# Re-placement of the first MLP layer's accumulators over the PSUM banks, with the matching waits, and a new order for the one-hot picks and transposes in the later phase

A Trainium2 kernel in raw Bass, reviewed for correctness before it was run.

## The reference

~~~python
import numpy as np
import jax
import jax.numpy as jnp
def _softmax(x, axis=-1):
    return jax.nn.softmax(x, axis=axis)
def _gelu(x):
    return jax.nn.gelu(x, approximate=True)
def _silu(x):
    return jax.nn.silu(x)
def _sigmoid(x):
    return jax.nn.sigmoid(x)
def _layernorm(x, axis=-1, eps=1e-05):
    m = jnp.mean(x, axis=axis, keepdims=True)
    v = jnp.var(x, axis=axis, keepdims=True)
    return (x - m) / jnp.sqrt(v + eps)
def _scatter_add(tgt, idx, src, axis=0):
    return tgt.at[idx].add(src)
def _segment_sum(src, seg, n):
    return jax.ops.segment_sum(src, seg, n)
kernel_name = 'mk_dlrm_tower_d1_rec_r8_fac55b'
def setup_inputs(seed: int=0):
    np.random.seed(seed)
    _w = jnp.asarray
    def _rec_inputs():
        import jax
        import jax.numpy as jnp
        _tk = jax.random.key(seed)
        ids = jnp.stack([jax.random.randint(jax.random.fold_in(_tk, 200 + f), (512,), 0, v, jnp.int32) for f, v in enumerate([12500, 1250, 125000, 1250, 12500, 12500, 1000, 1250, 1250, 1250, 12500, 1250, 1000, 1000, 1250, 12500, 1250, 1000, 12500, 1250, 1000, 1250, 1000, 1250, 1000, 12500])], axis=1)
        tbl_0 = 0.05 * jax.random.normal(jax.random.fold_in(_tk, 500 + 0), (12500, 128), jnp.float32)
        tbl_1 = 0.05 * jax.random.normal(jax.random.fold_in(_tk, 500 + 1), (1250, 128), jnp.float32)
        tbl_2 = 0.05 * jax.random.normal(jax.random.fold_in(_tk, 500 + 2), (125000, 128), jnp.float32)
        tbl_3 = 0.05 * jax.random.normal(jax.random.fold_in(_tk, 500 + 3), (1250, 128), jnp.float32)
        tbl_4 = 0.05 * jax.random.normal(jax.random.fold_in(_tk, 500 + 4), (12500, 128), jnp.float32)
        tbl_5 = 0.05 * jax.random.normal(jax.random.fold_in(_tk, 500 + 5), (12500, 128), jnp.float32)
        tbl_6 = 0.05 * jax.random.normal(jax.random.fold_in(_tk, 500 + 6), (1000, 128), jnp.float32)
        tbl_7 = 0.05 * jax.random.normal(jax.random.fold_in(_tk, 500 + 7), (1250, 128), jnp.float32)
        tbl_8 = 0.05 * jax.random.normal(jax.random.fold_in(_tk, 500 + 8), (1250, 128), jnp.float32)
        tbl_9 = 0.05 * jax.random.normal(jax.random.fold_in(_tk, 500 + 9), (1250, 128), jnp.float32)
        tbl_10 = 0.05 * jax.random.normal(jax.random.fold_in(_tk, 500 + 10), (12500, 128), jnp.float32)
        tbl_11 = 0.05 * jax.random.normal(jax.random.fold_in(_tk, 500 + 11), (1250, 128), jnp.float32)
        tbl_12 = 0.05 * jax.random.normal(jax.random.fold_in(_tk, 500 + 12), (1000, 128), jnp.float32)
        tbl_13 = 0.05 * jax.random.normal(jax.random.fold_in(_tk, 500 + 13), (1000, 128), jnp.float32)
        tbl_14 = 0.05 * jax.random.normal(jax.random.fold_in(_tk, 500 + 14), (1250, 128), jnp.float32)
        tbl_15 = 0.05 * jax.random.normal(jax.random.fold_in(_tk, 500 + 15), (12500, 128), jnp.float32)
        tbl_16 = 0.05 * jax.random.normal(jax.random.fold_in(_tk, 500 + 16), (1250, 128), jnp.float32)
        tbl_17 = 0.05 * jax.random.normal(jax.random.fold_in(_tk, 500 + 17), (1000, 128), jnp.float32)
        tbl_18 = 0.05 * jax.random.normal(jax.random.fold_in(_tk, 500 + 18), (12500, 128), jnp.float32)
        tbl_19 = 0.05 * jax.random.normal(jax.random.fold_in(_tk, 500 + 19), (1250, 128), jnp.float32)
        tbl_20 = 0.05 * jax.random.normal(jax.random.fold_in(_tk, 500 + 20), (1000, 128), jnp.float32)
        tbl_21 = 0.05 * jax.random.normal(jax.random.fold_in(_tk, 500 + 21), (1250, 128), jnp.float32)
        tbl_22 = 0.05 * jax.random.normal(jax.random.fold_in(_tk, 500 + 22), (1000, 128), jnp.float32)
        tbl_23 = 0.05 * jax.random.normal(jax.random.fold_in(_tk, 500 + 23), (1250, 128), jnp.float32)
        tbl_24 = 0.05 * jax.random.normal(jax.random.fold_in(_tk, 500 + 24), (1000, 128), jnp.float32)
        tbl_25 = 0.05 * jax.random.normal(jax.random.fold_in(_tk, 500 + 25), (12500, 128), jnp.float32)
        _rk = jax.random.fold_in(_tk, 7)
        r_dense_features = -0.000520686 + 1.00062 * jax.random.normal(jax.random.fold_in(_rk, 101), (512, 128), jnp.float32)
        W_top1 = 0.0405887 * jax.random.normal(jax.random.fold_in(_tk, 801), (607, 512), jnp.float32)
        W_top2 = 0.0441942 * jax.random.normal(jax.random.fold_in(_tk, 802), (512, 256), jnp.float32)
        W_top3 = 0.0625 * jax.random.normal(jax.random.fold_in(_tk, 803), (256, 1), jnp.float32)
        b_top1 = jnp.zeros((512,), jnp.float32)
        b_top2 = jnp.zeros((256,), jnp.float32)
        return (r_dense_features, ids, tbl_0, tbl_1, tbl_2, tbl_3, tbl_4, tbl_5, tbl_6, tbl_7, tbl_8, tbl_9, tbl_10, tbl_11, tbl_12, tbl_13, tbl_14, tbl_15, tbl_16, tbl_17, tbl_18, tbl_19, tbl_20, tbl_21, tbl_22, tbl_23, tbl_24, tbl_25, W_top1, b_top1, W_top2, b_top2, W_top3)
    r_dense_features, ids, tbl_0, tbl_1, tbl_2, tbl_3, tbl_4, tbl_5, tbl_6, tbl_7, tbl_8, tbl_9, tbl_10, tbl_11, tbl_12, tbl_13, tbl_14, tbl_15, tbl_16, tbl_17, tbl_18, tbl_19, tbl_20, tbl_21, tbl_22, tbl_23, tbl_24, tbl_25, W_top1, b_top1, W_top2, b_top2, W_top3 = _rec_inputs()
    def _L0_rec_setup():
        import jax, jax.numpy as jnp
        import numpy as np
        F = 26
        N = F + 1
        _TRIU_I, _TRIU_J = np.triu_indices(N, k=1)
        key = jax.random.key(seed)
        k1, k2 = jax.random.split(key)
        B, D = (2048, 128)
        dense_features = jax.random.normal(k1, (B, D), dtype=jnp.float32)
        sparse_features = jax.random.normal(k2, (B, F, D), dtype=jnp.float32)
        return {'dense_features': dense_features, 'sparse_features': sparse_features}
    _L0_rec_all = _L0_rec_setup()
    _L0_rec_in = {k: v for k, v in _L0_rec_all.items() if k in ()}
    del _L0_rec_all
    return {'r_dense_features': r_dense_features, 'ids': ids, 'tbl_0': tbl_0, 'tbl_1': tbl_1, 'tbl_2': tbl_2, 'tbl_3': tbl_3, 'tbl_4': tbl_4, 'tbl_5': tbl_5, 'tbl_6': tbl_6, 'tbl_7': tbl_7, 'tbl_8': tbl_8, 'tbl_9': tbl_9, 'tbl_10': tbl_10, 'tbl_11': tbl_11, 'tbl_12': tbl_12, 'tbl_13': tbl_13, 'tbl_14': tbl_14, 'tbl_15': tbl_15, 'tbl_16': tbl_16, 'tbl_17': tbl_17, 'tbl_18': tbl_18, 'tbl_19': tbl_19, 'tbl_20': tbl_20, 'tbl_21': tbl_21, 'tbl_22': tbl_22, 'tbl_23': tbl_23, 'tbl_24': tbl_24, 'tbl_25': tbl_25, 'W_top1': W_top1, 'b_top1': b_top1, 'W_top2': W_top2, 'b_top2': b_top2, 'W_top3': W_top3}
def reference(r_dense_features, ids, tbl_0, tbl_1, tbl_2, tbl_3, tbl_4, tbl_5, tbl_6, tbl_7, tbl_8, tbl_9, tbl_10, tbl_11, tbl_12, tbl_13, tbl_14, tbl_15, tbl_16, tbl_17, tbl_18, tbl_19, tbl_20, tbl_21, tbl_22, tbl_23, tbl_24, tbl_25, W_top1, b_top1, W_top2, b_top2, W_top3):
    import jax
    import jax.numpy as jnp
    def _L0_rec_ref(dense_features, sparse_features):
        import jax, jax.numpy as jnp
        import numpy as np
        F = 26
        N = F + 1
        _TRIU_I, _TRIU_J = np.triu_indices(N, k=1)
        combined = jnp.concatenate([dense_features[:, None, :], sparse_features], axis=1)
        interactions = jnp.einsum('bnd,bmd->bnm', combined, combined)
        interactions_flat = interactions[:, _TRIU_I, _TRIU_J]
        return jnp.concatenate([dense_features, interactions_flat], axis=1)
    e = jnp.stack([tbl_0[ids[:, 0]], tbl_1[ids[:, 1]], tbl_2[ids[:, 2]], tbl_3[ids[:, 3]], tbl_4[ids[:, 4]], tbl_5[ids[:, 5]], tbl_6[ids[:, 6]], tbl_7[ids[:, 7]], tbl_8[ids[:, 8]], tbl_9[ids[:, 9]], tbl_10[ids[:, 10]], tbl_11[ids[:, 11]], tbl_12[ids[:, 12]], tbl_13[ids[:, 13]], tbl_14[ids[:, 14]], tbl_15[ids[:, 15]], tbl_16[ids[:, 16]], tbl_17[ids[:, 17]], tbl_18[ids[:, 18]], tbl_19[ids[:, 19]], tbl_20[ids[:, 20]], tbl_21[ids[:, 21]], tbl_22[ids[:, 22]], tbl_23[ids[:, 23]], tbl_24[ids[:, 24]], tbl_25[ids[:, 25]]], axis=1)
    z = _L0_rec_ref(r_dense_features, e)
    z = z.reshape(z.shape[0], -1)
    h = jnp.concatenate([z, r_dense_features], axis=1)
    h = jnp.maximum(h @ W_top1 + b_top1, 0.0)
    h = jnp.maximum(h @ W_top2 + b_top2, 0.0)
    y = h @ W_top3
    return y
_drawn_inputs = setup_inputs
def setup_inputs(seed=0):
    import zlib
    import numpy as np
    out = dict(_drawn_inputs(seed))
    spreads = {'b_top1': (0.0, 0.1), 'b_top2': (0.0, 0.1)}
    factors = {}
    for name, (base, spread) in spreads.items():
        noise = np.random.default_rng([zlib.crc32(name.encode()), seed]).standard_normal(out[name].shape)
        drawn = base * np.exp(spread * noise) if base else spread * noise
        out[name] = jnp.asarray(drawn.astype(out[name].dtype))
    for name, factor in factors.items():
        out[name] = (out[name] * factor).astype(out[name].dtype)
    return out
~~~

## The kernel before

This version passed the check below.

~~~python
from contextlib import ExitStack
import concourse.bass as bass
from concourse import mybir
P = 128
ALU = mybir.AluOpType
ACT = mybir.ActivationFunctionType
F32 = mybir.dt.float32
F32R = mybir.dt.float32r
I32 = mybir.dt.int32
Q = 4
QP = P // Q
LINE = 4
SAMPLES = 4
SLOT = P
PARTS = 4
CHUNKS = 8
DVE_CHUNKS = (3, 6)
PICKED = (5, 7)
SPREAD = 4
RAW = 2
def dlrm_tower(nc, dense, ids, ids_by_table, tables, W1, b1, W2, b2, W3, out):
    B, D = dense.shape
    F = len(tables)
    N = F + 1
    H1 = W1.shape[1]
    H2 = W2.shape[1]
    TILES = B // P
    M1, M2 = H1 // P, H2 // P
    GROUPS = P // SAMPLES // PARTS
    HB = P // PARTS
    fit = [f for f in range(F) if tables[f].shape[0] <= CHUNKS * P and tables[f].shape[0] % CHUNKS == 0]
    A0, A = PICKED
    picked = fit[-A0:] + fit[-A:-A0]
    K = tables[picked[0]].shape[0] // CHUNKS
    assert all(tables[f].shape[0] == K * CHUNKS for f in picked)
    gathered_tables = [[f for f in range(F) if f not in picked[:n]] for n in PICKED]
    lines = []
    for t in range(TILES):
        features = [0] + [1 + f for f in gathered_tables[t * 2 // TILES]]
        lines += [(t, features[i:i + LINE]) for i in range(0, len(features), LINE)]
    def lines_of(tiles):
        return sum(t < tiles for t, _ in lines)
    COPIES = 2
    AT = COPIES
    COLS = N - 1
    T4 = (COLS - COPIES) // Q
    assert D == P and N + COPIES <= QP and T4 * Q == COLS - COPIES
    assert W1.shape[0] == 2 * D + N * (N - 1) // 2
    def first_pair_row(j):
        return D + j * N - j * (j + 1) // 2
    def runs(features):
        found, i = [], 0
        while i < len(features):
            step = features[i + 1] - features[i] if i + 1 < len(features) else 1
            n = 1
            while i + n < len(features) and features[i + n] == features[i] + n * step:
                n += 1
            if n == 2 and step > 1 and i + 2 < len(features):
                n, step = 1, 1
            found.append((i, features[i], step, n))
            i += n
        return found
    HALF = B // 2
    picks = [(0, a) for a in range(A0)] + [(1, a) for a in range(A)]
    splits = {i: a for i, (h, a) in enumerate(picks) if h == 0 or a >= A0}
    EARLY = A0 + 2
    def first_phase():
        line = 0
        for i in range(EARLY):
            yield "pick", i
            if i in (0, 1, 3, 4):
                yield "turn", line
                line += 1
        while line < lines_of(1):
            yield "turn", line
            line += 1
    def later_phases():
        line, pick = lines_of(1), EARLY
        for t in range(TILES):
            parts = [("interact", PARTS * t + i) for i in range(PARTS)]
            before = [("layer3", t - 1)] if t else []
            after = [("layer3", t)] if t == TILES - 1 else []
            work = [parts[0], *before, "pick", "turn", parts[1], "pick", parts[2], "pick", "turn", parts[3],
                    "turn", ("layer1_low", t), "turn", ("layer1_high", t), "turn", "turn", ("layer2", t), *after]
            for w in work:
                if w == "pick":
                    if pick < len(picks) and (t > 0 or pick not in splits):
                        yield "pick", pick
                        pick += 1
                elif w == "turn":
                    if line < min(lines_of(t + 2), len(lines)):
                        yield "turn", line
                        line += 1
                else:
                    yield w
            assert line == min(lines_of(t + 2), len(lines))
    order = [*first_phase(), *later_phases()]
    def before(what, work):
        return sum(w == what for w, _ in order[:order.index(work)])
    pick_copied_by = ["dve" if i % 2 == 0 else "act" for i in range(len(picks))]
    with ExitStack() as ctx:
        def sb(name, shape, dt=F32):
            return ctx.enter_context(nc.sbuf_tensor(name, shape, dt))
        def psum(name, shape):
            return ctx.enter_context(nc.psum_tensor(name, shape, F32))
        def sem(name):
            return ctx.enter_context(nc.semaphore(name))
        ids_sb = sb("ids_sb", [P, TILES, F], I32)
        ids_spread = sb("ids_spread", [P, SPREAD, HALF], I32)
        dense_sb = sb("dense_sb", [P, TILES, D])
        rows = sb("rows", [P, 2, F - A0, D])
        raw = sb("raw", [K, RAW, CHUNKS, D])
        high = sb("high", [K, A, CHUNKS, D], F32R)
        low = sb("low", [K, A, CHUNKS, D], F32R)
        onehot = sb("onehot", [K, 2, CHUNKS, HALF], F32R)
        row_of = sb("row_of", [K, CHUNKS])
        minus_row_of = sb("minus_row_of", [K, CHUNKS])
        turned = sb("turned", [P, TILES, P, QP])
        pairs = sb("pairs", [P, T4, P])
        ident = sb("ident", [P, P])
        zeros = sb("zeros", [P, H1])
        w_pairs = sb("w_pairs", [P, T4, H1])
        w_dense = sb("w_dense", [P, 2, H1])
        w2 = sb("w2", [P, M1, H2])
        w3 = sb("w3", [P, M2])
        bias1 = sb("bias1", [P, M1])
        bias2 = sb("bias2", [P, M2])
        h1 = sb("h1", [P, M1, P])
        h2 = sb("h2", [P, M2, P])
        y = sb("y", [1, B])
        ps_turn = [psum(f"ps_turn{i}", [P, LINE, P]) for i in range(2)]
        ps_pairs = [psum(f"ps_pairs{i}", [P, GROUPS, SLOT]) for i in range(2)]
        ps_mlp = [psum(f"ps_mlp{i}", [P, LINE, P]) for i in range(2)]
        ps_picked = [ps[:, 0:HALF // P, :] for ps in ps_mlp]
        ids0_loaded = sem("ids0_loaded")
        ids_loaded = sem("ids_loaded")
        dense_loaded = sem("dense_loaded")
        ident_zeroed = sem("ident_zeroed")
        constants_ready = sem("constants_ready")
        zeros_ready = sem("zeros_ready")
        gathered = [sem(f"gathered_{k}") for k in range(len(lines))]
        raw_loaded = [sem(f"raw_loaded_{i}") for i in range(RAW)]
        w_pairs_zeroed = sem("w_pairs_zeroed")
        w_pairs_loaded = sem("w_pairs_loaded")
        w_dense_loaded = sem("w_dense_loaded")
        w_dense_summed = sem("w_dense_summed")
        w2_loaded = sem("w2_loaded")
        small_loaded = sem("small_loaded")
        pads_zeroed = sem("pads_zeroed")
        ids_ready = [sem(f"ids_ready_{i}") for i in range(SPREAD)]
        high_ready = sem("high_ready")
        low_ready = sem("low_ready")
        onehot_dve = sem("onehot_dve")
        distance_act = sem("distance_act")
        onehot_act = sem("onehot_act")
        picked_ps = sem("picked_ps")
        picked_act = sem("picked_act")
        picked_dve = sem("picked_dve")
        turned_ps = sem("turned_ps")
        turned_sb = sem("turned_sb")
        pairs_ps = sem("pairs_ps")
        step0_act = sem("step0_act")
        step0_dve = sem("step0_dve")
        pairs_act = sem("pairs_act")
        pairs_dve = sem("pairs_dve")
        h1_ps = sem("h1_ps")
        h1_act = sem("h1_act")
        h1_dve = sem("h1_dve")
        h2_ps = sem("h2_ps")
        h2_act = sem("h2_act")
        h2_dve = sem("h2_dve")
        y_ps = sem("y_ps")
        y_ready = sem("y_ready")
        y_stored = sem("y_stored")
        def wait_picks(eng, n):
            for who, copied in (("act", picked_act), ("dve", picked_dve)):
                if who in pick_copied_by[:n]:
                    eng.wait_ge(copied, pick_copied_by[:n].count(who))
        def copy_turned(copy, k):
            t, features = lines[k]
            for i, f, step, n in runs(features):
                last = copy(turned[:, t, :, AT + f:AT + f + step * (n - 1) + 1:step],
                            ps_turn[k % 2][:, i:i + n, :].rearrange("d n b -> d b n"))
            for c in range(COPIES):
                f = N - COPIES + c
                if f in features:
                    last = copy(turned[:, t, :, c], ps_turn[k % 2][:, features.index(f), :])
            return last
        def copy_picked(copy, i):
            h, a = picks[i]
            f = 1 + picked[a]
            tiles = slice(h * HALF // P, (h + 1) * HALF // P)
            last = copy(turned[:, tiles, :, AT + f], ps_picked[i % 2])
            if f >= N - COPIES:
                last = copy(turned[:, tiles, :, f - (N - COPIES)], ps_picked[i % 2])
            return last
        def copy_pairs(copy, u, s, q):
            c = s * COLS + q
            b0 = u % PARTS * HB + s
            return copy(pairs[QP * q:QP * q + QP, :, b0:b0 + SAMPLES * (GROUPS - 1) + 1:SAMPLES]
                        .rearrange("i t g -> i g t"),
                        ps_pairs[u % 2][QP * s:QP * s + QP, :, c:c + Q * (T4 - 1) + 1:Q])
        def copy_last_pairs(copy, u, s):
            c = s * COLS + COLS - COPIES
            b0 = u % PARTS * HB + s
            return copy(pairs[0:COPIES, 0:COPIES, b0:b0 + SAMPLES * (GROUPS - 1) + 1:SAMPLES]
                        .rearrange("i t g -> i g t"),
                        ps_pairs[u % 2][QP * s:QP * s + COPIES, :, c:c + COPIES])
        block = ctx.enter_context(nc.Block())
        @block.sync
        def _(sp):
            def spread_ids(i):
                if i >= SPREAD:
                    sp.wait_ge(onehot_dve, 2 * (i - SPREAD + 1))
                    sp.wait_ge(distance_act, i - SPREAD + 1)
                h, a = picks[i]
                f = picked[a]
                sp.dma_start(ids_spread[:, i % SPREAD, :],
                             ids_by_table[f:f + 1, h * HALF:(h + 1) * HALF].to_broadcast([P, HALF]),
                             ).then_inc(ids_ready[i % SPREAD], 16)
            def load_raw(a):
                if a >= RAW:
                    sp.wait_ge(low_ready, a - RAW + 1)
                whole = K // 16 * 16
                table = tables[picked[a]].rearrange("(p c) d -> p c d", c=CHUNKS)
                for p0, p1 in ((0, whole), (whole, K)):
                    sp.dma_start(raw[p0:p1, a % RAW, :, :], table[p0:p1]).then_inc(raw_loaded[a % RAW], 16)
            sp.dma_start(ids_sb[:, 0, :], ids[0:P, :]).then_inc(ids0_loaded, 16)
            load_raw(0)
            spread_ids(0)
            sp.dma_start(ids_sb[:, 1:TILES, :],
                         ids[P:B, :].rearrange("(t p) f -> p t f", p=P)).then_inc(ids_loaded, 16)
            load_raw(1)
            spread_ids(1)
            sp.dma_start(dense_sb[:, :, :], dense.rearrange("(t p) d -> p t d", p=P)).then_inc(dense_loaded, 16)
            spread_ids(2)
            for a in range(RAW, A0):
                load_raw(a)
                spread_ids(a + 1)
            sp.dma_start(w_dense[:, 0, :], W1[0:D, :]).then_inc(w_dense_loaded, 16)
            sp.dma_start(w_dense[:, 1, :], W1[W1.shape[0] - D:W1.shape[0], :]).then_inc(w_dense_loaded, 16)
            sp.dma_start(w2[:, :, :], W2.rearrange("(k p) n -> p k n", p=P)).then_inc(w2_loaded, 16)
            sp.wait_ge(w_pairs_zeroed, 1)
            for j in range(COLS - COPIES):
                q, t4 = j % Q, j // Q
                r = first_pair_row(j)
                sp.dma_start(w_pairs[QP * q + AT + j + 1:QP * q + AT + N, t4, :],
                             W1[r:r + N - 1 - j, :]).then_inc(w_pairs_loaded, 16)
                if j % 4 == 0 and A0 + 1 + j // 4 < len(picks):
                    spread_ids(A0 + 1 + j // 4)
                    if A0 + j // 4 < A:
                        load_raw(A0 + j // 4)
            for c in range(COPIES):
                r = first_pair_row(COLS - COPIES + c)
                sp.dma_start(w_pairs[c:COPIES, c, :], W1[r:r + COPIES - c, :]).then_inc(w_pairs_loaded, 16)
            with nc.allow_non_contiguous_dma(reason="biases and the last weights, one value per partition"):
                sp.dma_start(bias1[:, :], b1.rearrange("(m p) -> p m", p=P)).then_inc(small_loaded, 16)
                sp.dma_start(bias2[:, :], b2.rearrange("(m p) -> p m", p=P)).then_inc(small_loaded, 16)
                sp.dma_start(w3[:, :], W3.rearrange("(m p) o -> p (m o)", p=P)).then_inc(small_loaded, 16)
            sp.wait_ge(y_ready, TILES)
            sp.dma_start(out.rearrange("b o -> o b"), y[:, :]).then_inc(y_stored, 16)
            sp.wait_ge(y_stored, 16)
        @block.gpsimd
        def _(pool):
            nc.gpsimd.memset(ident[:, :], 0.0).then_inc(ident_zeroed, 1)
            pool.wait_ge(ident_zeroed, 1)
            nc.gpsimd.affine_select(out=ident[:, :], in_=ident[:, :], compare_op=ALU.not_equal, fill=1.0,
                                    base=0, pattern=[[-1, P]], channel_multiplier=1).then_inc(constants_ready, 1)
            nc.gpsimd.iota(row_of[:, :], [[1, CHUNKS]], base=0, channel_multiplier=CHUNKS,
                           allow_small_or_imprecise_dtypes=True).then_inc(constants_ready, 1)
            nc.gpsimd.iota(minus_row_of[:, :], [[-1, CHUNKS]], base=0, channel_multiplier=-CHUNKS,
                           allow_small_or_imprecise_dtypes=True).then_inc(constants_ready, 1)
            for t in range(TILES):
                if t == 0:
                    pool.wait_ge(ids0_loaded, 16)
                if t == 1:
                    pool.wait_ge(ids_loaded, 16)
                if t >= 2:
                    pool.wait_ge(turned_ps, lines_of(t - 1))
                for i, f in enumerate(gathered_tables[t * 2 // TILES]):
                    pool.indirect_dma_start(
                        rows[:, t % 2, i, :], None, tables[f],
                        bass.IndirectOffsetOnAxis(ids_sb[:, t, f:f + 1], 0),
                    ).then_inc(gathered[lines_of(t) + (1 + i) // LINE], 16)
        @block.tensor
        def _(pe):
            def pick(i):
                h, a = picks[i]
                pe.wait_ge(high_ready, a + 1)
                pe.wait_ge(low_ready, a + 1)
                if n_layers := before("layer3", ("pick", i)):
                    pe.wait_ge(y_ready, n_layers)
                if i >= 2:
                    wait_picks(pe, i - 1)
                for c in range(CHUNKS):
                    if c == 0:
                        pe.wait_ge(onehot_dve, 2 * i + 1)
                    elif c == DVE_CHUNKS[0]:
                        pe.wait_ge(onehot_dve, 2 * i + 2)
                    elif c == DVE_CHUNKS[1]:
                        pe.wait_ge(onehot_act, i + 1)
                    for part in (high, low):
                        mm = pe.matmul(ps_picked[i % 2].rearrange("d t b -> d (t b)"), part[:, a, c, :],
                                       onehot[:, i % 2, c, :],
                                       start=(c == 0 and part is high), stop=(c == CHUNKS - 1 and part is low))
                mm.then_inc(picked_ps, 1)
            def turn(k):
                t, features = lines[k]
                if k == 0:
                    pe.wait_ge(constants_ready, 1)
                    pe.wait_ge(dense_loaded, 16)
                pe.wait_ge(gathered[k], 16 * (len(features) - (0 in features)))
                if k >= 2:
                    pe.wait_ge(turned_sb, k - 1)
                for i, f in enumerate(features):
                    src = dense_sb[:, t, :] if f == 0 else rows[:, t % 2, LINE * (k - lines_of(t)) + i - 1, :]
                    mm = pe.transpose(ps_turn[k % 2][:, i, :], src, ident[:, :])
                mm.then_inc(turned_ps, 1)
            def interact(u):
                t, part = divmod(u, PARTS)
                if part == 0:
                    if t == 0:
                        pe.wait_ge(pads_zeroed, 2)
                    if t % (TILES // 2) == 0:
                        wait_picks(pe, len(picks) if t else A0)
                    pe.wait_ge(turned_sb, lines_of(t + 1))
                if u >= 2:
                    pe.wait_ge(pairs_act, u - 1)
                    pe.wait_ge(pairs_dve, u - 1)
                for g in range(GROUPS):
                    b0 = part * HB + SAMPLES * g
                    four = turned[:, t, b0:b0 + SAMPLES, :]
                    mm = pe.matmul(ps_pairs[u % 2][:, g, 0:SAMPLES * COLS], four.rearrange("d s n -> d (s n)"),
                                   four[:, :, AT:AT + COLS], start=True, stop=True)
                mm.then_inc(pairs_ps, 1)
            def layer1_out(m):
                return ps_mlp[m // 2][:, m % 2, :]
            def layer1_low(t):
                if t == 0:
                    pe.wait_ge(w_dense_summed, 1)
                else:
                    pe.wait_ge(y_ready, t)
                wait_picks(pe, before("pick", ("layer1_low", t)))
                for m in range(M1):
                    pe.matmul(layer1_out(m), w_dense[:, 0, m * P:m * P + P], turned[:, t, :, AT],
                              start=(m % 2 == 0), stop=False, skip_group_check=True)
                if t == 0:
                    pe.wait_ge(w_pairs_loaded, 16 * COLS)
                pe.wait_ge(pairs_act, PARTS * (t + 1))
                pe.wait_ge(pairs_dve, PARTS * (t + 1))
                layer1_pairs(range(0, M1 // 2))
            def layer1_pairs(ms):
                for m in ms:
                    for t4 in range(T4):
                        mm = pe.matmul(layer1_out(m), w_pairs[:, t4, m * P:m * P + P], pairs[:, t4, :],
                                       start=False, stop=(t4 == T4 - 1), skip_group_check=True)
                mm.then_inc(h1_ps, 1)
            def layer2(t):
                if t == 0:
                    pe.wait_ge(w2_loaded, 16)
                pe.wait_ge(h1_act, t + 1)
                for m in range(M2):
                    for k in range(M1):
                        if m == 0 and k == M1 // 2:
                            pe.wait_ge(h1_dve, t + 1)
                        mm = pe.matmul(ps_mlp[m][:, 2, :], w2[:, k, m * P:m * P + P], h1[:, k, :],
                                       start=(k == 0), stop=(k == M1 - 1))
                    mm.then_inc(h2_ps, 1)
            def layer3(t):
                if t == 0:
                    pe.wait_ge(small_loaded, 48)
                pe.wait_ge(h2_act, t + 1)
                for k in range(M2):
                    if k == 1:
                        pe.wait_ge(h2_dve, t + 1)
                    mm = pe.matmul(ps_mlp[0][0:1, 3, :], w3[:, k:k + 1], h2[:, k, :],
                                   start=(k == 0), stop=(k == M2 - 1))
                mm.then_inc(y_ps, 1)
            for what, n in order:
                if what == "pick":
                    pick(n)
                elif what == "turn":
                    turn(n)
                elif what == "interact":
                    interact(n)
                elif what == "layer1_low":
                    layer1_low(n)
                elif what == "layer1_high":
                    layer1_pairs(range(M1 // 2, M1))
                elif what == "layer2":
                    layer2(n)
                else:
                    layer3(n)
        @block.scalar
        def _(act):
            def copy(dst, src):
                return nc.scalar.activation(dst, src, ACT.Copy)
            def split_high(a):
                act.wait_ge(raw_loaded[a % RAW], 32 * (a // RAW + 1))
                copy(high[:, a, :, :], raw[:, a % RAW, :, :]).then_inc(high_ready, 1)
            def onehot_rest(i):
                act.wait_ge(ids_ready[i % SPREAD], 16 * (i // SPREAD + 1))
                if i >= 2:
                    act.wait_ge(picked_ps, i - 1)
                for c in range(DVE_CHUNKS[1], CHUNKS):
                    last = nc.scalar.activation(onehot[:, i % 2, c, :], ids_spread[0:K, i % SPREAD, :],
                                                ACT.Abs, bias=minus_row_of[:, c:c + 1])
                last.then_inc(distance_act, 1)
                act.wait_ge(distance_act, i + 1)
                part = onehot[:, i % 2, DVE_CHUNKS[1]:CHUNKS, :]
                nc.scalar.activation(part, part.bitcast(F32), ACT.Relu, bias=1.0, scale=-1.0).then_inc(onehot_act, 1)
            act.wait_ge(zeros_ready, 1)
            copy(w_pairs[:, :, :], zeros[:, :].unsqueeze(1).to_broadcast([P, T4, H1])).then_inc(w_pairs_zeroed, 1)
            act.wait_ge(constants_ready, 3)
            split_high(0)
            split_high(1)
            onehot_rest(0)
            for what, n in order:
                if what == "pick":
                    if n + 2 in splits and n + 2 < A0:
                        split_high(splits[n + 2])
                    if n + 1 < len(picks):
                        onehot_rest(n + 1)
                    if pick_copied_by[n] == "act":
                        act.wait_ge(picked_ps, n + 1)
                        copy_picked(copy, n).then_inc(picked_act, 1)
                elif what == "turn":
                    act.wait_ge(turned_ps, n + 1)
                    copy_turned(copy, n).then_inc(turned_sb, 1)
                elif what == "interact":
                    act.wait_ge(pairs_ps, n + 1)
                    for s in range(0, SAMPLES // 2):
                        last = copy_pairs(copy, n, s, 0)
                    last.then_inc(step0_act, 1)
                    for s in range(0, SAMPLES // 2):
                        for q in range(1, Q):
                            copy_pairs(copy, n, s, q)
                    act.wait_ge(step0_act, n + 1)
                    for s in range(0, SAMPLES // 2):
                        last = copy_last_pairs(copy, n, s)
                    last.then_inc(pairs_act, 1)
                elif what == "layer1_low" and n == 0:
                    for a in range(A0, A):
                        split_high(a)
                elif what == "layer1_high":
                    if n == 0:
                        act.wait_ge(small_loaded, 48)
                    act.wait_ge(h1_ps, 2 * n + 1)
                    for m in range(0, M1 // 2):
                        last = nc.scalar.activation(h1[:, m, :], ps_mlp[0][:, m, :], ACT.Relu, bias=bias1[:, m:m + 1])
                    last.then_inc(h1_act, 1)
                elif what == "layer2":
                    act.wait_ge(h2_ps, M2 * n + 1)
                    nc.scalar.activation(h2[:, 0, :], ps_mlp[0][:, 2, :], ACT.Relu,
                                         bias=bias2[:, 0:1]).then_inc(h2_act, 1)
        @block.vector
        def _(dve):
            def copy(dst, src):
                return nc.vector.tensor_copy(dst, src)
            def split_low(a):
                dve.wait_ge(high_ready, a + 1)
                nc.vector.tensor_tensor(low[:, a, :, :], raw[:, a % RAW, :, :], high[:, a, :, :].bitcast(F32),
                                        ALU.subtract).then_inc(low_ready, 1)
            def onehot_first(i):
                dve.wait_ge(ids_ready[i % SPREAD], 16 * (i // SPREAD + 1))
                if i >= 2:
                    dve.wait_ge(picked_ps, i - 1)
                c0 = 0
                for c1 in DVE_CHUNKS:
                    n = [K, c1 - c0, HALF]
                    nc.vector.tensor_tensor(onehot[:, i % 2, c0:c1, :],
                                            ids_spread[0:K, i % SPREAD, :].unsqueeze(1).to_broadcast(n),
                                            row_of[:, c0:c1].unsqueeze(2).to_broadcast(n),
                                            ALU.is_equal).then_inc(onehot_dve, 1)
                    c0 = c1
            nc.vector.memset(zeros[:, :], 0.0).then_inc(zeros_ready, 1)
            for h in range(2):
                nc.vector.memset(turned[:, h * TILES // 2:(h + 1) * TILES // 2, :, AT + N:QP],
                                 0.0).then_inc(pads_zeroed, 1)
            dve.wait_ge(constants_ready, 3)
            split_low(0)
            onehot_first(0)
            for what, n in order:
                if what == "pick":
                    if n + 1 in splits and n + 1 < A0:
                        split_low(splits[n + 1])
                    if n + 1 < len(picks):
                        onehot_first(n + 1)
                    if pick_copied_by[n] == "dve":
                        dve.wait_ge(picked_ps, n + 1)
                        copy_picked(copy, n).then_inc(picked_dve, 1)
                    if n == EARLY - 1:
                        dve.wait_ge(w_dense_loaded, 32)
                        nc.vector.tensor_tensor(w_dense[:, 0, :], w_dense[:, 0, :], w_dense[:, 1, :],
                                                ALU.add).then_inc(w_dense_summed, 1)
                elif what == "interact":
                    dve.wait_ge(pairs_ps, n + 1)
                    for s in range(SAMPLES // 2, SAMPLES):
                        last = copy_pairs(copy, n, s, 0)
                    last.then_inc(step0_dve, 1)
                    for s in range(SAMPLES // 2, SAMPLES):
                        for q in range(1, Q):
                            copy_pairs(copy, n, s, q)
                    dve.wait_ge(step0_dve, n + 1)
                    for s in range(SAMPLES // 2, SAMPLES):
                        last = copy_last_pairs(copy, n, s)
                    last.then_inc(pairs_dve, 1)
                elif what == "layer1_low" and n == 0:
                    for a in range(A0, A):
                        split_low(a)
                elif what == "layer1_high":
                    if n == 0:
                        dve.wait_ge(small_loaded, 48)
                    dve.wait_ge(h1_ps, 2 * n + 2)
                    for m in range(M1 // 2, M1):
                        last = nc.vector.tensor_scalar(h1[:, m, :], ps_mlp[1][:, m % 2, :], bias1[:, m:m + 1], 0.0,
                                                       ALU.add, ALU.max)
                    last.then_inc(h1_dve, 1)
                elif what == "layer2":
                    dve.wait_ge(h2_ps, M2 * n + 2)
                    nc.vector.tensor_scalar(h2[:, 1, :], ps_mlp[1][:, 2, :], bias2[:, 1:2], 0.0,
                                            ALU.add, ALU.max).then_inc(h2_dve, 1)
                elif what == "layer3":
                    dve.wait_ge(y_ps, n + 1)
                    copy(y[:, n * P:n * P + P], ps_mlp[0][0:1, 3, :]).then_inc(y_ready, 1)
_TABLES = 26
_INS = (["r_dense_features", "ids"] + [f"tbl_{i}" for i in range(_TABLES)]
        + ["W_top1", "b_top1", "W_top2", "b_top2", "W_top3"])
def kernel(**inputs):
    import numpy as _np
    import concourse.bacc as _bacc
    from concourse import mybir as _mybir
    from concourse.bass_utils import run_bass_kernel_spmd as _run
    nc = _bacc.Bacc("TRN2", target_bir_lowering=False, num_devices=1)
    arrays, args = {}, {}
    for name in _INS:
        a = _np.ascontiguousarray(inputs[name])
        arrays[f"in_{name}_dram"] = a
        args[name] = nc.dram_tensor(f"in_{name}_dram", a.shape, _mybir.dt.from_np(a.dtype), kind="ExternalInput").ap()
    a = _np.ascontiguousarray(_np.asarray(inputs["ids"]).T)
    arrays["in_ids_by_table_dram"] = a
    args["ids_by_table"] = nc.dram_tensor("in_ids_by_table_dram", a.shape, _mybir.dt.from_np(a.dtype),
                                          kind="ExternalInput").ap()
    out = nc.dram_tensor("out_dram", (inputs["ids"].shape[0], 1), _mybir.dt.float32, kind="ExternalOutput").ap()
    dlrm_tower(nc, args["r_dense_features"], args["ids"], args["ids_by_table"], [args[f"tbl_{i}"] for i in range(_TABLES)],
               args["W_top1"], args["b_top1"], args["W_top2"], args["b_top2"], args["W_top3"], out)
    r = _run(nc, [arrays], core_ids=[0])
    return r.results[0]["out_dram"]
~~~

## The change

The first MLP layer makes four 128-column blocks. The change gives them three banks: blocks 0 and 1 stay in `ps_mlp[0]`, block 2 sits alone in `ps_mlp[1]`, and block 3 moves into the first bank of `ps_pairs[0]`, which is idle once the tile's third interaction part has been copied out. VectorE can then apply bias and ReLU to block 2 while TensorE still accumulates block 3, and ScalarE takes blocks 0, 1 and 3. The picks of the later phase are spread differently between the interaction parts, so that TensorE has other work while the pair copies drain.

~~~diff
--- before.py
+++ after.py
@@ -79,10 +79,12 @@
         for t in range(TILES):
             parts = [("interact", PARTS * t + i) for i in range(PARTS)]
             before = [("layer3", t - 1)] if t else []
             after = [("layer3", t)] if t == TILES - 1 else []
-            work = [parts[0], *before, "pick", "turn", parts[1], "pick", parts[2], "pick", "turn", parts[3],
-                    "turn", ("layer1_low", t), "turn", ("layer1_high", t), "turn", "turn", ("layer2", t), *after]
+            picks_now = ["pick", None, "pick", "pick"] if t == 0 else [None, "pick", "pick", None]
+            work = [parts[0], *before, picks_now[0], parts[1], picks_now[1], "turn", parts[2], picks_now[2], "turn",
+                    parts[3], picks_now[3], "turn", ("layer1_low", t), "turn", ("layer1_high", t), "turn", "turn",
+                    ("layer2", t), *after]
             for w in work:
                 if w == "pick":
                     if pick < len(picks) and (t > 0 or pick not in splits):
                         yield "pick", pick
@@ -90,9 +92,9 @@
                 elif w == "turn":
                     if line < min(lines_of(t + 2), len(lines)):
                         yield "turn", line
                         line += 1
-                else:
+                elif w:
                     yield w
             assert line == min(lines_of(t + 2), len(lines))
     order = [*first_phase(), *later_phases()]
     def before(what, work):
@@ -130,8 +132,9 @@
         y = sb("y", [1, B])
         ps_turn = [psum(f"ps_turn{i}", [P, LINE, P]) for i in range(2)]
         ps_pairs = [psum(f"ps_pairs{i}", [P, GROUPS, SLOT]) for i in range(2)]
         ps_mlp = [psum(f"ps_mlp{i}", [P, LINE, P]) for i in range(2)]
+        ps_h1 = [ps_mlp[0][:, 0, :], ps_mlp[0][:, 1, :], ps_mlp[1][:, 0, :], ps_pairs[0][:, 0, :]]
         ps_picked = [ps[:, 0:HALF // P, :] for ps in ps_mlp]
         ids0_loaded = sem("ids0_loaded")
         ids_loaded = sem("ids_loaded")
         dense_loaded = sem("dense_loaded")
@@ -332,38 +335,42 @@
                     four = turned[:, t, b0:b0 + SAMPLES, :]
                     mm = pe.matmul(ps_pairs[u % 2][:, g, 0:SAMPLES * COLS], four.rearrange("d s n -> d (s n)"),
                                    four[:, :, AT:AT + COLS], start=True, stop=True)
                 mm.then_inc(pairs_ps, 1)
-            def layer1_out(m):
-                return ps_mlp[m // 2][:, m % 2, :]
             def layer1_low(t):
                 if t == 0:
                     pe.wait_ge(w_dense_summed, 1)
                 else:
                     pe.wait_ge(y_ready, t)
                 wait_picks(pe, before("pick", ("layer1_low", t)))
                 for m in range(M1):
-                    pe.matmul(layer1_out(m), w_dense[:, 0, m * P:m * P + P], turned[:, t, :, AT],
-                              start=(m % 2 == 0), stop=False, skip_group_check=True)
+                    if m == M1 - 1:
+                        pe.wait_ge(pairs_act, PARTS * t + PARTS - 1)
+                        pe.wait_ge(pairs_dve, PARTS * t + PARTS - 1)
+                    pe.matmul(ps_h1[m], w_dense[:, 0, m * P:m * P + P], turned[:, t, :, AT],
+                              start=(m != 1), stop=False, skip_group_check=True)
                 if t == 0:
                     pe.wait_ge(w_pairs_loaded, 16 * COLS)
                 pe.wait_ge(pairs_act, PARTS * (t + 1))
                 pe.wait_ge(pairs_dve, PARTS * (t + 1))
-                layer1_pairs(range(0, M1 // 2))
-            def layer1_pairs(ms):
-                for m in ms:
-                    for t4 in range(T4):
-                        mm = pe.matmul(layer1_out(m), w_pairs[:, t4, m * P:m * P + P], pairs[:, t4, :],
-                                       start=False, stop=(t4 == T4 - 1), skip_group_check=True)
-                mm.then_inc(h1_ps, 1)
+                for m in range(0, M1 // 2):
+                    layer1_pairs(m)
+            def layer1_pairs(m):
+                for t4 in range(T4):
+                    mm = pe.matmul(ps_h1[m], w_pairs[:, t4, m * P:m * P + P], pairs[:, t4, :],
+                                   start=False, stop=(t4 == T4 - 1), skip_group_check=True)
+                if m > 0:
+                    mm.then_inc(h1_ps, 1)
             def layer2(t):
                 if t == 0:
                     pe.wait_ge(w2_loaded, 16)
-                pe.wait_ge(h1_act, t + 1)
+                pe.wait_ge(h1_act, 2 * t + 1)
                 for m in range(M2):
                     for k in range(M1):
-                        if m == 0 and k == M1 // 2:
+                        if m == 0 and k == M1 - 2:
                             pe.wait_ge(h1_dve, t + 1)
+                        if m == 0 and k == M1 - 1:
+                            pe.wait_ge(h1_act, 2 * t + 2)
                         mm = pe.matmul(ps_mlp[m][:, 2, :], w2[:, k, m * P:m * P + P], h1[:, k, :],
                                        start=(k == 0), stop=(k == M1 - 1))
                     mm.then_inc(h2_ps, 1)
             def layer3(t):
@@ -385,9 +392,10 @@
                     interact(n)
                 elif what == "layer1_low":
                     layer1_low(n)
                 elif what == "layer1_high":
-                    layer1_pairs(range(M1 // 2, M1))
+                    for m in range(M1 // 2, M1):
+                        layer1_pairs(m)
                 elif what == "layer2":
                     layer2(n)
                 else:
                     layer3(n)
@@ -444,12 +452,13 @@
                         split_high(a)
                 elif what == "layer1_high":
                     if n == 0:
                         act.wait_ge(small_loaded, 48)
-                    act.wait_ge(h1_ps, 2 * n + 1)
-                    for m in range(0, M1 // 2):
-                        last = nc.scalar.activation(h1[:, m, :], ps_mlp[0][:, m, :], ACT.Relu, bias=bias1[:, m:m + 1])
-                    last.then_inc(h1_act, 1)
+                    for ms, made in (((0, 1), 1), ((3,), 3)):
+                        act.wait_ge(h1_ps, 3 * n + made)
+                        for m in ms:
+                            last = nc.scalar.activation(h1[:, m, :], ps_h1[m], ACT.Relu, bias=bias1[:, m:m + 1])
+                        last.then_inc(h1_act, 1)
                 elif what == "layer2":
                     act.wait_ge(h2_ps, M2 * n + 1)
                     nc.scalar.activation(h2[:, 0, :], ps_mlp[0][:, 2, :], ACT.Relu,
                                          bias=bias2[:, 0:1]).then_inc(h2_act, 1)
@@ -510,13 +519,11 @@
                         split_low(a)
                 elif what == "layer1_high":
                     if n == 0:
                         dve.wait_ge(small_loaded, 48)
-                    dve.wait_ge(h1_ps, 2 * n + 2)
-                    for m in range(M1 // 2, M1):
-                        last = nc.vector.tensor_scalar(h1[:, m, :], ps_mlp[1][:, m % 2, :], bias1[:, m:m + 1], 0.0,
-                                                       ALU.add, ALU.max)
-                    last.then_inc(h1_dve, 1)
+                    dve.wait_ge(h1_ps, 3 * n + 2)
+                    nc.vector.tensor_scalar(h1[:, 2, :], ps_h1[2], bias1[:, 2:3], 0.0,
+                                            ALU.add, ALU.max).then_inc(h1_dve, 1)
                 elif what == "layer2":
                     dve.wait_ge(h2_ps, M2 * n + 2)
                     nc.vector.tensor_scalar(h2[:, 1, :], ps_mlp[1][:, 2, :], bias2[:, 1:2], 0.0,
                                             ALU.add, ALU.max).then_inc(h2_dve, 1)
~~~

## The check

The check is the build for the chip, then a run in the instruction-level simulator with its race detector on. The run must end, and the outputs must be finite and agree with the reference within bounds. The ways it can end:

A. it passes
B. a data race: two accesses to the same memory (SBUF, PSUM or DRAM) that nothing orders, a PSUM bank conflict among them
C. a semaphore race: a wait that different increments can meet, or an increment or clear that is not ordered with a wait and can change what the wait sees
D. deadlock or hang: instructions wait on each other for ever, whether the build finds the cycle, the simulator stops, or the run times out
E. NaN or inf turns up in an output or on the way
F. wrong values: finite, but they differ from the reference by more than the check allows
G. a read of memory that was never written or still holds another tile's data, or an access out of bounds
H. the build refuses the kernel: no space, an operand or instruction that the hardware rules do not allow, or a check of the builder such as low-precision accumulation
I. the chip stops the program with an error

## The review, before the run

Sizes: TILES=4, M1=4, M2=2, PARTS=4, 12 picks, and lines per tile 6, 6, 5, 5. PSUM is full: two banks of `ps_turn`, two for each `ps_pairs`, two of `ps_mlp`.

**The borrowed bank, `ps_pairs[0][:, 0, :]`, deserves the least trust.** Its last use in tile t is `interact(4t+2)`, which ScalarE and VectorE copy out. Before the m=3 matmul, TensorE waits for `pairs_act` and `pairs_dve` to reach `PARTS * t + PARTS - 1` = 4t+3, which is exactly the end of those copies. Part 4t+3 uses `ps_pairs[1]`, in other banks.

The next writer is `interact(4t+4)`. Its own wait is only `u-1` = 4t+3, which does not cover ScalarE's read of block 3. That read is covered by `pe.wait_ge(h1_act, 2 * t + 2)` in `layer2(t)`, which precedes `interact(4t+4)` in TensorE's order. VectorE returns to the bank only after `pairs_ps` reaches 4t+5, so it is ordered too.

**Accumulation bits.** `start=(m != 1)` starts m=0, 2 and 3, each in its own bank. Block 1 follows block 0 in the bank just cleared, so its first matmul overwrites. The PSUM page of the Trainium skill says a start clears the bits of the whole bank, so another start in the middle of the m=3 group would lose its partial sum. Between m=3's first matmul and its pair matmuls in `layer1_high` come only the pairs of blocks 0 and 1, at most one turn into `ps_turn`, and block 2. No interaction or pick stands there.

**Counts.** `if m > 0` gives `h1_ps` three increments per tile: 3n+1 after block 1, 3n+2 after block 2, 3n+3 after block 3. ScalarE waits for 3n+1 and 3n+3, VectorE for 3n+2. `h1_act` rises by two per tile and `h1_dve` by one. `layer2` waits for 2t+1 before k=0, `h1_dve` t+1 before k=2, and 2t+2 before k=3. The counts hold over all four tiles, and each semaphore has one incrementing engine.

**Bank conflicts.**
- ScalarE reads `ps_mlp[0]` after 3n+1, while TensorE writes `ps_turn`, `ps_mlp[1]` and `ps_pairs[0]`.
- VectorE reads `ps_mlp[1]` while TensorE accumulates block 3 elsewhere.
- `layer2` enters `ps_mlp[0]` after 2t+1 and `ps_mlp[1]` after the `h1_dve` wait.

**New order.** Tile 0 places picks 7, 8 and 9 after parts 0, 2 and 3. Tile 1 places picks 10 and 11 after parts 1 and 2. Each `work` list still has six "turn" entries, so lines 6–11, 12–16 and 17–21 finish and the assert holds. `None` is skipped by `elif w:`.

Pick 9 now stands after part 3, but `layer1_low(0)` calls `wait_picks` over the ten picks before it, so `ps_mlp` is free. Picks 10 and 11 wait for `y_ready` 1. Their high and low tables are split at `layer1_low(0)`. `interact(8)` waits for all twelve picks.

**Deadlock.** TensorE, ScalarE and VectorE walk the same `order`. `spread_ids(11)` needs only one-hot 7, made at pick 6 in the first phase, so the weight loads do not wait on the moved picks. ScalarE's wait for 3n+3 needs nothing that it does later. T10 and T11 need `turned_sb` 9 and 10, which ScalarE supplies before `layer1_high(0)`.

**Buffers used again.** `h1` is rewritten only after an `h1_ps` increment that follows the previous `layer2` on TensorE. `pairs` is rewritten after the next `pairs_ps`. Gathers into `rows` still wait for the old tile's lines through `turned_ps`.

**Shapes and numerics.** `ps_h1[3]` is a contiguous [128, 128] block inside one bank. Bias columns 0, 1, 3 and 2 match their blocks. The arithmetic of each block is unchanged. Leftovers in columns 104–127 of the borrowed slot are never read by the pair copies, whose last column is 103. No call to the removed `layer1_out` remains.

Chances: A 0.93, B 0.03, C 0.005, D 0.01, E 0.002, F 0.013, G 0.003, H 0.005, I 0.002.

Forecast: A

## The result

The version passed the check.

## Which parts matter

Each of these was run through the same check:

- the change without its part at lines 336 to 346 (from `def layer1_out(m):`) of the kernel before: gave wrong values ("output 0 (512, 1): relative error 6.117e-01 (under 2e-2 is asked for); farthest at (472, 0): 0.21133968234062195 for -0.39498648047447205")
- the change without its part at lines 448 to 518 (from `act.wait_ge(h1_ps, 2 * n + 1)`) of the kernel before: deadlocked ("DeadlockException: Deadlock detected! / simulate(): machine quiescent with 49 timeline(s) still parked — deadlock: /   core 0 I-1341: parked on SemWait { wait: SyncWait { sync_type: semaphore, id: 159, ant_name: Some("h2_ps"), wait_mode: sem_ge_imm, wait_value: Some(1), wait_reg: None }, receive_overhead_ns: 8 }")

## Why

**The borrowed bank.** Block 3 now accumulates in `ps_pairs[0][:, 0, :]`, whose last user before it in tile t is `interact(4t+2)`. ScalarE and VectorE copy that part out. TensorE waits with `pe.wait_ge(pairs_act, PARTS * t + PARTS - 1)` and the same line for `pairs_dve`, both 4t+3, so the copies have finished before the first block 3 matmul. `interact(4t+3)` does not give this order by itself. Its own wait is for 4t+2, and it works in `ps_pairs[1]`. Dropping only the two waits was not run.

**The way out of that bank.** ScalarE reads block 3 after `h1_ps` 3t+3. The next writer is `interact(4t+4)`, whose pair waits ask only for 4t+3 copies. One order comes from `pe.wait_ge(h1_act, 2 * t + 2)` in `layer2(t)`, which stands before `interact(4t+4)` in TensorE's stream. Another comes from the `turned_sb` wait in `interact(4t+4)`, which counts every line of tile t+1: at least one of those lines is copied by ScalarE after its read of block 3.

**The two halves of each sum must share a destination.** Dense and pair matmuls both use `ps_h1[m]`. The run without the part from `def layer1_out(m):` sent the dense matmuls to `layer1_out(m)` and left the pairs on `ps_h1[m]`. For m=3 these are `ps_mlp[1][:, 1, :]` and `ps_pairs[0][:, 0, :]`, so block 3 lost its dense share. That version gave wrong values, with relative error 6.117e-01.

By the PSUM page of the Trainium skill, a start clears the written-bits of its whole bank. The start of interaction group 3 therefore left the bits of slot 0 clear, and the first pair matmul overwrote the old contents. The same run also dropped the 4t+3 waits, but there the dense matmuls did not enter the borrowed bank. It therefore says nothing about those waits.

**Start flags.** With `start=(m != 1)`, block 1 follows block 0 in the bank that was just cleared. A start on block 1 would clear block 0's bits, and block 0's first pair matmul would then overwrite its dense share (not run).

**Counts.** `if m > 0` gives `h1_ps` three increments per tile. ScalarE waits for 3n+1 and 3n+3 and increments `h1_act` after each. VectorE waits for 3n+2. `layer2` uses 2t+1, then `h1_dve` t+1, then 2t+2.

The run without the part from `act.wait_ge(h1_ps, 2 * n + 1)` restored the old evacuation on both engines and deadlocked:
- On TensorE, `layer2(0)` waits for `h1_act` 2 before k=3 of m=0, ahead of the first `mm.then_inc(h2_ps, 1)`.
- On ScalarE, the old `layer1_high(0)` gives one increment. After two turns comes `act.wait_ge(h2_ps, M2 * n + 1)` with value 1 in its layer2 item, and the next `h1_act` increment lies in tile 1.
- So TensorE waits for ScalarE's second `h1_act`, and ScalarE waits for TensorE's first `h2_ps`. The message names `h2_ps` with value 1, which in the code only ScalarE's wait at n=0 has.

**Picks.** `layer1_low(0)` calls `wait_picks` over the ten picks before it, which covers pick 9 after part 3. Picks 10 and 11 wait for `y_ready` 1, and `interact(8)` waits for all twelve.

**Not settled.** Each run removed several lines at once. No run isolates the 4t+3 waits, the start flags, the VectorE line or the new pick order. Nothing shown says whether the change saves time.

## On a chip

The pass shows that the simulator's race detector found no unordered access in the built order; no run on a chip is shown. By the PSUM page of the Trainium skill, two engines in one bank and quadrant at once raise `PSUM_COLLISION` and can return wrong data, so on a chip too the borrowed bank rests on the 4t+3 waits and, on the way out, on the `h1_act` wait of 2t+2 together with the `turned_sb` wait of the next tile's first interaction. Chip timing is open: nothing shown.

## The review in hindsight

The review forecast A and was right. The deciding step was to follow the borrowed bank in both directions. It matched the wait of 4t+3 to the copies of `interact(4t+2)`, and it saw that the next interaction's own pair wait "does not cover ScalarE's read of block 3". It then found a cover in `pe.wait_ge(h1_act, 2 * t + 2)`, though by calling the pair wait the only one it passed over the `turned_sb` wait of `interact(4t+4)`, which also comes after that read.

Its count of two `h1_act` and three `h1_ps` increments per tile is the agreement whose loss deadlocked one of the runs. Its remark that "No call to the removed `layer1_out` remains" touches the other run only in part. That run failed because the dense and pair halves of block 3 had different destinations, and the review did not say in so many words that both now go through `ps_h1[m]`.

One small flaw is in the writing: "T10 and T11" is never explained, though the turn counts behind it are correct.

## What to carry to other kernels

When an accumulator moves to another bank, check that every matmul of the group moved with it; in the run where only the pair matmuls used the new place, the values were wrong. When a step is split into more signals, count the increments and waits on all engines together; old evacuation code beside the new `layer2` waits deadlocked. For a bank borrowed from another phase, find the wait that covers the last reader before it and the wait that covers its own reader before the next writer. Check the start flags per bank as well, since a start clears the written-bits of the whole bank in the quadrants it writes.
